# Retimed software pipeline: batch-1 and batch-2 preparation, down-weight sums, late weight sums and ScalarE order in the first pass

A Trainium2 kernel in raw Bass, reviewed for correctness before it was run.

## The reference

~~~python
import numpy as np
import jax
import jax.numpy as jnp
def _softmax(x, axis=-1):
    return jax.nn.softmax(x, axis=axis)
def _gelu(x):
    return jax.nn.gelu(x, approximate=True)
def _silu(x):
    return jax.nn.silu(x)
def _sigmoid(x):
    return jax.nn.sigmoid(x)
def _layernorm(x, axis=-1, eps=1e-05):
    m = jnp.mean(x, axis=axis, keepdims=True)
    v = jnp.var(x, axis=axis, keepdims=True)
    return (x - m) / jnp.sqrt(v + eps)
def _scatter_add(tgt, idx, src, axis=0):
    return tgt.at[idx].add(src)
def _segment_sum(src, seg, n):
    return jax.ops.segment_sum(src, seg, n)
kernel_name = 'mk_cond_seq_d1_seqx_r2_8b4419'
def setup_inputs(seed: int=0):
    np.random.seed(seed)
    _w = jnp.asarray
    def _rec_inputs():
        import jax
        import jax.numpy as jnp
        _rk = jax.random.key(seed)
        x = -0.0003929 + 0.9999 * jax.random.normal(jax.random.fold_in(_rk, 1), (4, 1024, 512), jnp.float32)
        _lenS = 1024 - jax.random.randint(jax.random.fold_in(_rk, 7), (4,), 0, max(1, 1024 // 4) + 1, jnp.int32)
        _lenS2 = 1024 - jax.random.randint(jax.random.fold_in(_rk, 8), (4,), 0, max(1, 1024 // 4) + 1, jnp.int32)
        cond_256 = -0.0209273 + 1.04763 * jax.random.normal(jax.random.fold_in(_rk, 11), (4, 128), jnp.float32)
        return (x, cond_256)
    x, cond_256 = _rec_inputs()
    def _L0_cond_setup():
        import jax, jax.numpy as jnp
        import numpy as np
        EPS = 1e-06
        def act_quant(x):
            scale = 127.0 / jnp.clip(jnp.max(jnp.abs(x), axis=-1, keepdims=True), 1e-05, None)
            return jnp.clip(jnp.round(x * scale), -128.0, 127.0) / scale
        def weight_quant(w):
            scale = 1.0 / jnp.clip(jnp.mean(jnp.abs(w)), 1e-05, None)
            return jnp.clip(jnp.round(w * scale), -1.0, 1.0) / scale
        key = jax.random.key(seed)
        k0, k1, k2, k3, k4 = jax.random.split(key, 5)
        B, S, D, FF, C = (4, 2048, 512, 2048, 128)
        return {'x': jax.random.normal(k0, (B, S, D), jnp.float32), 'cond': jax.random.normal(k1, (B, C), jnp.float32), 'norm_w': jax.random.normal(k2, (D, C), jnp.float32) * 0.02, 'up_w': jax.random.normal(k3, (2 * FF, D), jnp.float32) * 0.02, 'down_w': jax.random.normal(k4, (D, FF), jnp.float32) * 0.02}
    _L0_cond_all = _L0_cond_setup()
    _L0_cond_in = {k: v for k, v in _L0_cond_all.items() if k in ('norm_w', 'up_w', 'down_w')}
    del _L0_cond_all
    return {'x': x, 'cond_256': cond_256, 'L0_cond_norm_w': _L0_cond_in['norm_w'], 'L0_cond_up_w': _L0_cond_in['up_w'], 'L0_cond_down_w': _L0_cond_in['down_w']}
def reference(x, cond_256, L0_cond_norm_w, L0_cond_up_w, L0_cond_down_w):
    import jax
    import jax.numpy as jnp
    def _L0_cond_ref(x, cond, norm_w, up_w, down_w):
        import jax, jax.numpy as jnp
        import numpy as np
        EPS = 1e-06
        def act_quant(x):
            scale = 127.0 / jnp.clip(jnp.max(jnp.abs(x), axis=-1, keepdims=True), 1e-05, None)
            return jnp.clip(jnp.round(x * scale), -128.0, 127.0) / scale
        def weight_quant(w):
            scale = 1.0 / jnp.clip(jnp.mean(jnp.abs(w)), 1e-05, None)
            return jnp.clip(jnp.round(w * scale), -1.0, 1.0) / scale
        scale = cond @ norm_w.T + 1.0
        ms = jnp.mean(x * x, axis=-1, keepdims=True)
        h = x * (scale[:, None, :] * jax.lax.rsqrt(ms + EPS))
        u = h @ up_w.T
        val, gate = jnp.split(u, 2, axis=-1)
        h = val * jax.nn.gelu(gate, approximate=False)
        hq = h + jax.lax.stop_gradient(act_quant(h) - h)
        wq = down_w + jax.lax.stop_gradient(weight_quant(down_w) - down_w)
        y = hq @ wq.T
        return y + x
    x = _L0_cond_ref(x, cond_256, L0_cond_norm_w, L0_cond_up_w, L0_cond_down_w)
    return x
_drawn_inputs = setup_inputs
def setup_inputs(seed=0):
    import zlib
    import numpy as np
    out = dict(_drawn_inputs(seed))
    spreads = {}
    factors = {}
    for name, (base, spread) in spreads.items():
        noise = np.random.default_rng([zlib.crc32(name.encode()), seed]).standard_normal(out[name].shape)
        drawn = base * np.exp(spread * noise) if base else spread * noise
        out[name] = jnp.asarray(drawn.astype(out[name].dtype))
    for name, factor in factors.items():
        out[name] = (out[name] * factor).astype(out[name].dtype)
    return out
~~~

## The kernel before

This version passed the check below.

Parts that the change does not touch are left out, as marked.

~~~python
import math
from contextlib import ExitStack
import concourse.bass as bass
from concourse import mybir
P = 128
ALU = mybir.AluOpType
ACT = mybir.ActivationFunctionType
F32 = mybir.dt.float32
I32 = mybir.dt.int32
FP16 = mybir.dt.float16
BF16 = mybir.dt.bfloat16
AX = mybir.AxisListType
ROUND = 1.5 * 2.0 ** 23
EXPONENT = 0x7F800000
RSQRT_SEED = 0x5F3759DF
W_TOP = 2.0 ** 14
X_TOP = 2.0 ** 8
EPS = 1e-6
QMAX = 127.0
CLIP = 1e-5
OA21 = -1
OA22, OA11, OA12, OS3, OS1, OS2, OS4 = range(7)
XB11, XT1, XT2, XT3, XB21, XB22, XN4, XB12 = range(8)
NOP = 7
def bass_cond_norm_geglu_bitlinear(
# ... lines 26 to 33 left out
):
    T, D = x_rows.shape
    NB, _, cols = x_cols.shape
    C, B = cond_t.shape
    J = up_t.shape[0]
    KT = D // P
    TB = T // NB
    HB = TB // 2
    TT = TB // P
    WJ = 2 * KT * P
    WO = NOP * 2 * P
    WA = 4 * 2 * P
    WS = 4 * 2 * P
    WL = WA + WS
    PAD = 2 * P
    XO = NOP * 2 * HB
    PER_B = NB // B
    DC = WJ // D
    ND = J // DC
    NJ = NB * J
    LS = 4
    RS = 3
    NV = 3
    NG = 2
    assert C == P and TB == 512 and D == 512 and cols == KT * TB and J == 16 and WJ == DC * D and NB == 8
    x_rows = x_rows.rearrange("(b p i) d -> b p (i d)", p=P, i=TT)
    out = out.rearrange("(b p i) d -> b p (i d)", p=P, i=TT)
    S_TILES = 10
    SUM_AT = (3, 5, 6, 8, 9, 11, 12, 14, 17, 19, 31, 32, 35, 36, 39, 40)
    SUM_EARLY = 8
    def in_seven(n):
        return n >= 2 * J or J <= n < J + S_TILES
    def sevens(n):
        return n - 2 * J + S_TILES if n >= 2 * J else min(max(n - J, 0), S_TILES)
    def made(c):
        if c == 0:
            return (XB11, XB12, XB21, XB22)
        if c == 1:
            return (XB11, XB12, XT1, XT2, XT3, XB21, XB22, XN4)
        return (XB11, XT1, XT2, XT3, XB21, XB22, XN4)
    def made_before(c):
        return sum(len(made(k)) for k in range(c))
    def made_at(c, k):
        return made_before(c) + made(c).index(k) + 1
    Q_ORDER = [*range(2, J), 0, 1]
    Q_AT = {j: k for k, j in enumerate(Q_ORDER)}
    Q_FIRST = 3
    Q_COUNT = (2, 1, 1) * 4
    def h_home(b, j):
        return J + j if j < 2 and b % 2 == 1 else j
    with ExitStack() as ctx:
        def sb(name, shape, dt):
            return ctx.enter_context(nc.sbuf_tensor(name, shape, dt))
        def sem(name):
            return ctx.enter_context(nc.semaphore(name))
        lo_dram = nc.dram_tensor("w_lo_dram", [J, P, WL], FP16, kind="Internal").ap()
# ... lines 90 to 131 left out
        dequant = sb("dequant", [P, 2, TT], F32)
        d_sums = sb("d_sums", [P, ND], F32)
        d_sum = sb("d_sum", [P, 1], F32)
        d_one = sb("d_one", [P, 1], F32)
# ... lines 136 to 139 left out
        ps_v = ctx.enter_context(nc.psum_tensor("ps_v", [P, NV, TB], F32))
        ps_g = ctx.enter_context(nc.psum_tensor("ps_g", [P, NG, TB], F32))
        ps_y = ctx.enter_context(nc.psum_tensor("ps_y", [P, 2, TB], F32))
        ps_m = ctx.enter_context(nc.psum_tensor("ps_m", [P, TB], F32))
# ... lines 144 to 197 left out
        v2_ready = sem("v2_ready")
        val_ready = sem("val_ready")
        gate_ready = sem("gate_ready")
        g_ready = sem("g_ready")
        h_ready = sem("h_ready")
        h_abs_ready = sem("h_abs_ready")
        h_max_ready = sem("h_max_ready")
        max_rows = sem("max_rows")
        row_step = sem("row_step")
        scale_ready = sem("scale_ready")
        dequant_ready = sem("dequant_ready")
        scale_rows = sem("scale_rows")
        scaled_ready = sem("scaled_ready")
        q_ready = sem("q_ready")
        round_step = sem("round_step")
        q_act_ready = sem("q_act_ready")
        y_ready = sem("y_ready")
        y_done = sem("y_done")
        RS_STEPS = 11
        def spread_rs_at(c):
            return J // 2 + 1 if c == 1 else (c - 1) * J
        def rsqrt_at(c):
            return {1: 8, 2: 14, 3: J + 12, 4: 2 * J + 15}.get(c, (c - 2) * J + 11)
        def squares_at(c, i):
            return {1: 3, 2: 10, 3: J + 8, 4: 2 * J + 11}.get(c, (c - 2) * J + 6) + i
        def xs_tile(c, i):
            return (c - 1) * TT + i
        def y_tile(c, i):
            return c * TT + i
        def operand(k):
            return {
                XB11: xt[:, 0:2, 0:HB],
                XB12: xt[:, 0:2, HB:TB],
                XT1: ta[:],
                XT2: tb[:],
                XT3: xt[:, 0:2, HB:TB],
                XB21: xt[:, 2:4, 0:HB],
                XB22: xt[:, 2:4, HB:TB],
                XN4: ta[:],
            }[k]
        def x_at(c, k):
            if k == XB12:
                return (XT1 if c == 0 else XN4) * 2 * HB
            return ((c % 2) * NOP + k) * 2 * HB
        def wb(j):
            return PAD + j * WO
        def sum_tile(k):
            if k < SUM_EARLY:
                return w_lo[:, (k % LS) * WL + WA:(k % LS + 1) * WL]
            return xs[:, k % 2, :].bitcast(FP16)
        def sum_store(k):
            if k < SUM_EARLY:
                return sum_stored[k % LS], 16 * (k // LS + 1)
            return sum_stored[LS + k % 2], 16 * ((k - SUM_EARLY) // 2 + 1)
        block = ctx.enter_context(nc.Block())
        @block.sync
        def _(sp):
# ... lines 255 to 271 left out
            def load_lo(n):
# ... lines 273 to 279 left out
                if in_seven(n):
# ... lines 281 to 283 left out
                    sp.dma_start(w_lo[:, at + PAD:at + WL], lo_dram[j][:, PAD:WL]).then_inc(lo_loaded[n % LS], 16)
                else:
                    sp.dma_start(w_lo[:, at:at + WA], lo_dram[j][:, 0:WA]).then_inc(lo_loaded[n % LS], 16)
            def load_xt(c):
                if c >= 1:
                    sp.wait_ge(x_lo_ready, made_before(c) - (1 if c >= 2 else 0))
                sp.dma_start(xt[:].rearrange("p k n -> p (k n)"), x_cols[c]).then_inc(xt_loaded, 16)
            def load_xs(c, i):
# ... lines 292 to 294 left out
                if c in (3, 4) and i < 2:
                    stored, count = sum_store((SUM_EARLY if c == 3 else J - 2) + t % 2)
                    sp.wait_ge(stored, count)
                sp.dma_start(xs[:, t % 2, :], x_rows[c][:, i * D:(i + 1) * D]).then_inc(xs_loaded[t % 2], 16)
# ... lines 299 to 301 left out
            def store_late(k):
# ... lines 303 to 305 left out
                sp.dma_start(out[c][:, i * D:(i + 1) * D], res_late[k]).then_inc(late_stored, 16)
            def load_res(c, i):
                u = y_tile(c, i)
                if u >= 2:
                    sp.wait_ge(y_stored[u % 2], 16 * (u // 2))
                else:
                    sp.wait_ge(dw_ready, J)
                sp.dma_start(res[:, u % 2, :], x_rows[c][:, i * D:(i + 1) * D]).then_inc(res_loaded[u % 2], 16)
            def store_y(c, i):
                u = y_tile(c, i)
                sp.wait_ge(y_done, u + 1)
                sp.dma_start(out[c][:, i * D:(i + 1) * D], res[:, u % 2, :]).then_inc(y_stored[u % 2], 16)
            def load_down_sum(k):
                if k >= 4:
                    sp.wait_ge(d_summed, k - 3)
# ... lines 321 to 324 left out
                if k >= 6:
                    sp.wait_ge(dw_ready, k - 5)
                sp.dma_start(down_raw[k % 6], down_t[:, k * D:(k + 1) * D]).then_inc(down_loaded[k % 6], 16)
            sp.dma_start(cond_sb, cond_t).then_inc(consts_loaded, 16)
            sp.dma_start(norm_sb, norm_t).then_inc(consts_loaded, 16)
            sp.dma_start(xs_first, x_rows[0]).then_inc(xs_first_loaded, 16)
            load_up(0)
            load_xt(0)
            load_up(1)
            load_up(2)
            load_xs(1, 0)
            load_xs(1, 1)
            for n in range(NJ):
                b, j = divmod(n, J)
                if b == 0:
                    if j + RS < J:
                        load_up(j + RS)
                    store_lo(j)
                    if j == 1:
                        load_xt(1)
                    if 9 <= j < 13:
                        load_down_sum(j - 9)
                for k in range(J):
                    if n == max(SUM_AT[k] - (3 if k < S_TILES else 2), 0):
                        load_sum(k)
                    if n == SUM_AT[k] + 2:
                        store_sum(k)
                if J - 2 <= n < J + 2:
                    load_down_sum(n - J + 6)
                for k in range(J):
                    if n == (J + 2 if k < 2 else J + 5 if k < 6 else J + 3 + k // 2):
                        load_down(k)
                if j == 0 and 1 <= b < NB - 1:
                    load_xt(b + 1)
                for c in range(1, NB):
                    for i in range(TT):
                        if xs_tile(c, i) >= 2 and n == squares_at(c, i) - 1:
                            load_xs(c, i)
                if b >= 1 and j in (13, 14):
                    load_res(b - 1, j - 13)
                if b >= 2 and j < 4:
                    if j in (1, 2):
                        load_res(b - 2, j + 1)
                    store_y(b - 2, j)
                if b == NB - 1 and j in (4, 5, 6):
                    if j == 4:
                        sp.wait_ge(x_lo_ready, made_before(NB))
                    load_late(2 * (j - 4))
                    load_late(2 * (j - 4) + 1)
                if n + 3 >= J and n + 3 < NJ:
                    load_lo(n + 3)
            store_y(NB - 2, 0)
            store_y(NB - 2, 1)
            for k in range(6):
                store_late(k)
            for k in range(2):
                sp.wait_ge(y_stored[k], (NB * TT - 6) // 2 * 16)
            sp.wait_ge(late_stored, 6 * 16)
        @block.tensor
        def _(pe):
            met = set()
            def product(n, op, xop, bank, half, start=False):
# ... lines 387 to 392 left out
                for kt in range(2):
# ... lines 394 to 401 left out
                    last = pe.matmul(to, w_lo[:, wl:wl + P], hi, start=False, stop=(kt == 1), skip_group_check=True)
                return last
            def direct_first(n):
                b, j = divmod(n, J)
                if b == 0:
                    pe.wait_ge(w_ready, j + 1)
                else:
                    pe.wait_ge(lo_loaded[n % LS], 16 * ((n - J) // LS + 1))
                    pe.wait_ge(a21_kept, 1)
                if n >= NV:
                    pe.wait_ge(h_ready, n - NV + 1)
                product(n, OA21, XB11, ps_v[:, n % NV, :], 0, start=True)
                product(n, OA21, XB12, ps_v[:, n % NV, :], 1)
                if n >= NG:
                    pe.wait_ge(g_ready, n - NG + 1)
                product(n, OA11, XB11, ps_g[:, n % NG, :], 0, start=True)
                product(n, OA11, XB12, ps_g[:, n % NG, :], 1)
            def direct_second(n):
                product(n, OA12, XB21, ps_g[:, n % NG, :], 0)
                product(n, OA12, XB22, ps_g[:, n % NG, :], 1).then_inc(gate_ready, 1)
                product(n, OA22, XB21, ps_v[:, n % NV, :], 0)
                product(n, OA22, XB22, ps_v[:, n % NV, :], 1).then_inc(val_ready, 1)
            def first_pair(n):
                pe.wait_ge(lo_loaded[n % LS], 16 * ((n - J) // LS + 1))
# ... lines 426 to 429 left out
                bank = ps_v[:, n % NV, :]
                product(n, OA11, XB11, bank, 0, start=True)
                product(n, OS1, XT1, bank, 1).then_inc(pair_ready, 1)
            def second(n):
                pe.wait_ge(pair_copied, 2 * (sevens(n) + 1))
                product(n, OS2, XT2, ps_v[:, n % NV, :], 0).then_inc(u2_ready, 1)
            def third(n):
                pe.wait_ge(g_seeded, sevens(n) + 1)
                product(n, OS3, XT3, ps_v[:, n % NV, :], 0).then_inc(u3_ready, 1)
            def gates(n):
                bank = ps_g[:, n % NG, :]
                product(n, OA12, XB21, bank, 0)
                product(n, OS4, XB22, bank, 1).then_inc(gate_ready, 1)
            def fourth(n):
                pe.wait_ge(v2_ready, sevens(n) + 1)
                product(n, OA22, XN4, ps_v[:, n % NV, :], 0).then_inc(val_ready, 1)
            def turn(k, column):
                return pe.transpose(ps_y[:, 1, k * P:(k + 1) * P], column.to_broadcast([P, P]), ident[:])
            def turn_peak(j):
                pe.wait_ge(w_clamped, j + 1)
# ... lines 450 to 496 left out
            for n in range(NJ + 1):
                b, j = divmod(n, J)
                seven, seven_before = n < NJ and in_seven(n), n >= 1 and in_seven(n - 1)
                if seven:
                    first_pair(n)
                elif n < NJ:
                    direct_first(n)
                if seven_before:
                    third(n - 1)
                    gates(n - 1)
                if seven:
                    second(n)
                if seven_before:
                    fourth(n - 1)
                if n < NJ and not seven:
                    direct_second(n)
                if b == 0 and j + 2 < J:
                    turn_peak(j + 2)
                if n == NJ:
                    break
                if n == J + 3:
                    pe.wait_ge(d_sum_ready, 1)
                    turn(3, d_sum[:]).then_inc(d_rows, 1)
                if 1 <= b and j == 2:
                    spread_scale(b - 1)
                for c in range(1, NB):
                    if n == spread_rs_at(c):
                        spread_rs(c)
                if b >= 2 and j < 3:
                    down(b - 2, j + 1)
                if b >= 1 and j == J - 1:
                    down(b - 1, 0)
                if 1 <= b and j == 1:
                    turn_max(b - 1)
            down(NB - 2, 1)
            turn_max(NB - 1)
            down(NB - 2, 2)
            spread_scale(NB - 1)
            down(NB - 2, 3)
            banks = [ps_v[:, 0, :], ps_v[:, 1, :], ps_v[:, 2, :], ps_g[:, 0, :]]
            def last_down(j, i):
                return pe.matmul(banks[i], q_last[:, j * TB + i * P:j * TB + (i + 1) * P],
                                 dw[:, j * D:(j + 1) * D], start=(j == 0), stop=(j == J - 1))
            def quantized(j):
                if j % 2 == 0:
                    pe.wait_ge(q_ready, (NB - 1) * J + j // 2 + 1)
                else:
                    pe.wait_ge(q_act_ready, (j + 1) // 2)
            for j in range(J - 4):
# ... lines 546 to 555 left out
        def _(act):
            def copies(n):
# ... lines 558 to 562 left out
                act.copy(p5[:, sevens(n) % 2, :], ps_v[:, n % NV, HB:TB]).then_inc(pair_copied, 1)
            def gelu(n):
                act.wait_ge(gate_ready, n + 1)
                if n < J:
# ... lines 567 to 576 left out
            def square(c, i):
                if i == 0 and c >= 1:
                    act.wait_ge(rs_ready, c)
                if c == 0:
                    act.wait_ge(xs_first_loaded, 16)
                    tile, done = xs_first[:, i * D:(i + 1) * D], sumsq_first
                else:
                    t = xs_tile(c, i)
                    act.wait_ge(xs_loaded[t % 2], 16 * (t // 2 + 1))
                    tile, done = xs[:, t % 2, :], sumsq_ready
                act.activation(tile, tile, ACT.Square, accum_out=sumsq[:, i:i + 1]).then_inc(done, 1)
            def high(c, k):
                if k in (XB11, XB12):
                    act.wait_ge(xn_ready, c * KT + 2)
                elif k in (XB21, XB22):
                    act.wait_ge(xn_ready, c * KT + 4)
                else:
                    act.wait_ge(t_ready, (c - 1) * 4 + {XT1: 1, XT2: 2, XT3: 3, XN4: 4}[k])
                if c >= 2:
                    act.wait_ge(val_ready, 2 * J if (c, k) == (2, XN4) else (c - 1) * J)
                at = x_at(c, k)
                act.copy(x_hi[:, at:at + 2 * HB].rearrange("p (a n) -> p a n", a=2), operand(k)).then_inc(x_hi_ready, 1)
            def weight_bound(j):
                act.wait_ge(up_loaded[j % RS], (j // RS + 1) * 16)
                if j >= 2:
                    act.wait_ge(w_rows, j - 1)
                act.activation(junk[j % 2], raw[j % RS], ACT.Abs,
                               accum_out=peak[:, j % 2:j % 2 + 1]).then_inc(w_peak, 1)
            def weight_high(j):
                act.wait_ge(w_scaled, j + 1)
                act.activation(w_hi[:, wb(j) - PAD:wb(j) - PAD + WA], raw[j % RS], ACT.Copy,
# ... lines 608 to 612 left out
            def sum_high(k):
                if k == S_TILES - 1:
                    act.wait_ge(a21_kept, 1)
                act.wait_ge(s_step, 4 * (k + 1))
                act.wait_ge(val_ready, k + 2 if k < S_TILES else J + min(k + 2, J))
                act.activation(w_hi[:, wb(k) + WA - PAD:wb(k) + WO], sums[:, (k % 2) * WS:(k % 2 + 1) * WS], ACT.Copy,
                               scale=w_scale[:, k:k + 1]).then_inc(ws_hi_ready, 1)
            def sum_down(k):
                act.wait_ge(down_sum_loaded[k % 4], (k // 4 + 1) * 16)
                if k >= 2:
                    act.wait_ge(d_summed, k - 1)
                act.activation(junk[k % 2], down_sum_raw[k % 4], ACT.Abs,
                               accum_out=d_sums[:, k:k + 1]).then_inc(d_summed, 1)
            def low_down(k):
                act.wait_ge(d_pass, 2 * k + 2)
                act.activation(dw[:, k * D:(k + 1) * D], down_raw[k % 6], ACT.Copy, bias=-ROUND).then_inc(dw_ready, 1)
            square(0, 0)
            square(0, 1)
            weight_bound(0)
            weight_bound(1)
            weight_high(0)
            high(0, XB11)
            high(0, XB12)
            high(0, XB21)
            high(0, XB22)
            for n in range(NJ + 2):
                b, j = divmod(n, J)
                if n < NJ and in_seven(n):
                    copies(n)
                if b == 0 and n >= 1:
                    gelu(n - 1)
                if n >= 2:
                    absolute(n - 2)
                if 1 <= n < NJ + 1 and b >= 1:
                    gelu(n - 1)
                if b == 0:
                    if j + 1 < J:
                        weight_high(j + 1)
                    if j + 2 < J:
                        weight_bound(j + 2)
                    if j == 12:
                        high(1, XB11)
                        high(1, XB12)
                        high(1, XT1)
                        high(1, XT2)
                    if j == 13:
                        high(1, XT3)
                        high(1, XB21)
                    if j == 14:
                        high(1, XB22)
                        high(1, XN4)
                if n == 2 * J:
                    high(2, XN4)
                if n == J:
                    keep_a21()
                for k in range(J):
                    if n == SUM_AT[k]:
                        sum_high(k)
                if 1 <= b < NB - 1:
                    if j == 2:
                        high(b + 1, XB11)
                        high(b + 1, XT1)
                        high(b + 1, XT2)
                        high(b + 1, XT3)
                    if j == 3:
                        high(b + 1, XB21)
                        high(b + 1, XB22)
                        if b >= 2:
                            high(b + 1, XN4)
                for c in range(1, NB):
                    for i in range(TT):
                        if n == squares_at(c, i):
                            square(c, i)
                if J + 5 <= n < J + 13:
                    low_down(2 * (n - J - 5))
                    low_down(2 * (n - J - 5) + 1)
                if J - 2 <= n < J + 2:
                    sum_down(2 * (n - J + 2))
                    sum_down(2 * (n - J + 2) + 1)
            for j in range(1, J, 2):
                at = h_home(NB - 1, j) * TB
                act.wait_ge(scaled_ready, (NB - 1) * J + j + 1)
                act.activation(h[:, at:at + TB], h[:, at:at + TB], ACT.Copy, bias=ROUND).then_inc(round_step, 1)
                act.wait_ge(round_step, (j + 1) // 2)
                act.activation(q_last[:, j * TB:(j + 1) * TB], h[:, at:at + TB], ACT.Copy,
                               bias=-ROUND).then_inc(q_act_ready, 1)
        @block.gpsimd
        def _(pool):
            pool.memset(ident[:], 0.0).then_inc(ident_ready, 1)
            pool.wait_ge(ident_ready, 1)
            pool.affine_select(out=ident[:], in_=ident[:], compare_op=ALU.not_equal, fill=1.0, base=0,
                               pattern=[[-1, P]], channel_multiplier=1).then_inc(ident_ready, 1)
            def sum_weights(k):
                a21, a22, a11, a12 = [sums[:, (k % 2) * WS + i * 2 * P:(k % 2) * WS + (i + 1) * 2 * P] for i in range(4)]
                pool.wait_ge(sum_loaded[k % 2], (k // 2 + 1) * 16)
                pool.tensor_tensor(a22, a21, a22, ALU.add).then_inc(s_step, 1)
                pool.wait_ge(s_step, 4 * k + 1)
                pool.tensor_tensor(a21, a11, a21, ALU.subtract).then_inc(s_step, 1)
                pool.wait_ge(s_step, 4 * k + 2)
# ... lines 712 to 721 left out
                    pool.wait_ge(cs_step, 5)
                pool.tensor_scalar(w_unscale[:, j:j + 1], p2[:, j % 2:j % 2 + 1], cs_unscale[:], None,
                                   ALU.mult).then_inc(w_unscaled, 1)
            def quantize_down(k):
                part = down_raw[k % 6]
                pool.wait_ge(down_loaded[k % 6], (k // 6 + 1) * 16)
                pool.tensor_scalar(part, part, d_scale[:], ROUND, ALU.mult, ALU.add).then_inc(d_pass, 1)
                pool.wait_ge(d_pass, 2 * k + 1)
                pool.tensor_scalar(part, part, ROUND + 1.0, ROUND - 1.0, ALU.min, ALU.max).then_inc(d_pass, 1)
            weight_clamp(0)
            weight_clamp(1)
            weight_unscale(0)
            for n in range(SUM_AT[-1]):
                if n + 1 < J:
                    weight_unscale(n + 1)
                if n + 2 < J:
                    weight_clamp(n + 2)
                for k in range(J):
                    if n + 1 == SUM_AT[k]:
                        sum_weights(k)
                if n == J + 4:
                    pool.wait_ge(d_scale_ready, 1)
                    for k in range(J):
                        quantize_down(k)
        @block.vector
        def _(dve):
            def power_of_two(slot, step, count, top, scale):
                a, p = peak_all[:, slot:slot + 1], p2[:, slot:slot + 1]
                dve.wait_ge(step, count)
                dve.tensor_scalar(p.bitcast(I32), a.bitcast(I32), EXPONENT, None, ALU.bitwise_and).then_inc(step, 1)
                dve.wait_ge(step, count + 1)
                return dve.tensor_scalar(scale.bitcast(I32), p.bitcast(I32), -1.0,
                                         float((254 << 23) + int(math.log2(top)) * (1 << 23)), ALU.mult, ALU.add)
            def weight_scale(j):
                slot = j % 2
                dve.wait_ge(w_rows, j + 1)
                dve.tensor_reduce(peak_all[:, slot:slot + 1], ps_y[:, 1, slot * P:(slot + 1) * P], AX.X,
                                  ALU.max).then_inc(w_step, 1)
                if j >= 2:
                    dve.wait_ge(w_unscaled, j - 1)
                power_of_two(slot, w_step, 2 * j + 1, W_TOP, w_scale[:, j:j + 1]).then_inc(w_scaled, 1)
# ... lines 763 to 771 left out
            def sum_low(k):
# ... lines 773 to 776 left out
                if k >= SUM_EARLY:
                    dve.wait_ge(sumsq_ready, 2 * TT if k < S_TILES else 3 * TT)
                if k >= SUM_EARLY + 2:
                    stored, count = sum_store(k - 2)
# ... lines 781 to 784 left out
            def rsqrt(c):
                base = c * RS_STEPS
                if c == 0:
                    dve.wait_ge(sumsq_first, TT)
                else:
                    dve.wait_ge(sumsq_ready, c * TT)
                if c >= 1:
# ... lines 792 to 800 left out
                for k in range(3):
# ... lines 802 to 808 left out
                    if k < 2:
                        last.then_inc(rs_step, 1)
                        dve.wait_ge(rs_step, base + 3 * k + 6)
                    else:
                        last.then_inc(rs_ready, 1)
            def norm(c, kt):
                dve.wait_ge(rs_rows, c + 1)
                dve.wait_ge(xt_loaded, (c + 1) * 16)
                at = kt * B + c // PER_B
                dve.scalar_tensor_tensor(out=xt[:, kt, :], in0=xt[:, kt, :], scalar=cs[:, at:at + 1], in1=ps_m[:],
                                         op0=ALU.mult, op1=ALU.mult).then_inc(xn_ready, 1)
            def difference(c, k):
                before = (c - 1) * 4
                if k == XT1:
                    dve.wait_ge(xn_ready, c * KT + 2)
                    dve.tensor_tensor(ta[:], xt[:, 0:2, HB:TB], xt[:, 0:2, 0:HB], ALU.subtract).then_inc(t_ready, 1)
                elif k == XT2:
                    dve.wait_ge(xn_ready, c * KT + 4)
                    dve.wait_ge(t_ready, before + 1)
                    dve.tensor_tensor(tb[:], xt[:, 2:4, HB:TB], ta[:], ALU.subtract).then_inc(t_ready, 1)
                elif k == XT3:
                    dve.wait_ge(t_ready, before + 1)
                    if c == 1:
                        dve.wait_ge(x_lo_ready, made_at(c, XB12))
                    dve.tensor_tensor(xt[:, 0:2, HB:TB], xt[:, 2:4, HB:TB], xt[:, 0:2, HB:TB],
                                      ALU.subtract).then_inc(t_ready, 1)
                else:
                    dve.wait_ge(t_ready, before + 2)
                    dve.wait_ge(x_lo_ready, made_at(c, XT1))
                    dve.tensor_tensor(ta[:], xt[:, 2:4, 0:HB], tb[:], ALU.subtract).then_inc(t_ready, 1)
            def low(c, k):
                at = x_at(c, k)
                dve.wait_ge(x_hi_ready, made_at(c, k))
# ... lines 842 to 864 left out
            def peak_of(n):
                b, j = divmod(n, J)
                dve.wait_ge(h_abs_ready, n + 1)
                if j == 0:
                    if b >= 1:
                        dve.wait_ge(max_rows, b)
                    dve.tensor_copy(h_max[:], g[:, n % 3, :]).then_inc(h_max_ready, 1)
                else:
                    dve.wait_ge(h_max_ready, n)
                    dve.tensor_tensor(h_max[:], g[:, n % 3, :], h_max[:], ALU.max).then_inc(h_max_ready, 1)
# ... lines 875 to 893 left out
            def rounded(b, j, to):
                at = h_home(b, j) * TB
                dve.wait_ge(scaled_ready, b * J + (Q_AT[j] if b < NB - 1 else j) + 1)
                if 1 <= b < NB - 1:
                    dve.wait_ge(y_ready, b * TT)
                dve.tensor_scalar(to[:, j * TB:(j + 1) * TB], h[:, at:at + TB], ROUND, ROUND, ALU.add,
                                  ALU.subtract).then_inc(q_ready, 1)
            def residual(b, i, bank):
# ... lines 902 to 905 left out
                if late >= 0:
                    dve.wait_ge(late_loaded[late], 16)
                    tile = res_late[late]
                else:
                    dve.wait_ge(res_loaded[u % 2], 16 * (u // 2 + 1))
                    tile = res[:, u % 2, :]
# ... lines 912 to 933 left out
            weight_scale(0)
            norm(0, 0)
            norm(0, 1)
            weight_low(0)
            low(0, XB11)
            low(0, XB12)
            norm(0, 2)
            norm(0, 3)
            low(0, XB21)
            low(0, XB22)
            for n in range(NJ + 2):
                b, j = divmod(n, J)
                if 1 <= b < NB and j == 2:
                    row_scales(b - 1)
                if b == 0 and j + 1 < J:
                    weight_scale(j + 1)
                if n >= 2:
                    hidden(n - 2)
                if b == 0:
                    for k in range(J):
                        if n == SUM_AT[k] + 1:
                            sum_low(k)
                    if j + 1 < J:
                        weight_low(j + 1)
                if 1 <= n < NJ + 1 and in_seven(n - 1):
                    second_val(n - 1)
                if n >= 2:
                    peak_of(n - 2)
                if b >= 2 and j < 4 and n < NJ:
                    residual(b - 2, j, ps_y[:, j % 2, :])
                k = j - Q_FIRST
                tiles = []
                if 1 <= b < NB and 0 <= k < len(Q_COUNT):
                    tiles = Q_ORDER[sum(Q_COUNT[:k]):sum(Q_COUNT[:k + 1])]
                for t in tiles:
                    scaled(b - 1, t)
                if n < NJ and in_seven(n):
                    seed_gate(n)
                for t in tiles:
                    rounded(b - 1, t, q)
                if b == 0:
                    if j == 10:
                        norm(1, 0)
                        norm(1, 1)
                    if j == 11:
                        norm(1, 2)
                        norm(1, 3)
                    if j == 12:
                        difference(1, XT1)
                        difference(1, XT2)
                        low(1, XB11)
                        low(1, XB12)
                    if j == 13:
                        difference(1, XT3)
                        low(1, XT1)
                    if j == 14:
                        difference(1, XN4)
                        low(1, XT2)
                        low(1, XT3)
                    if j == 15:
                        low(1, XB21)
                        low(1, XB22)
                        low(1, XN4)
                if n == 2 * J:
                    low(2, XN4)
                for k in range(J):
                    if b >= 1 and n == SUM_AT[k] + 1:
                        sum_low(k)
                if b == 1 and j == 2:
                    dve.wait_ge(d_summed, ND)
                    dve.tensor_reduce(d_sum[:], d_sums[:], AX.X, ALU.add).then_inc(d_sum_ready, 1)
                if b == 1 and j == 4:
                    dve.wait_ge(d_rows, 1)
                    dve.tensor_copy(d_one[:], ps_y[:, 1, 3 * P:3 * P + 1]).then_inc(d_step, 1)
                    dve.wait_ge(d_step, 1)
                    dve.tensor_scalar(ps_y[:, 1, 3 * P:4 * P], ps_y[:, 1, 3 * P:4 * P], d_one[:], None,
                                      ALU.subtract).then_inc(d_step, 1)
                    dve.wait_ge(d_step, 2)
                    dve.tensor_reduce(d_total[:], ps_y[:, 1, 3 * P:4 * P], AX.X, ALU.add).then_inc(d_step, 1)
                    dve.wait_ge(d_step, 3)
                    dve.scalar_tensor_tensor(out=d_total[:], in0=d_one[:], scalar=float(P), in1=d_total[:],
                                             op0=ALU.mult, op1=ALU.add).then_inc(d_step, 1)
                    dve.wait_ge(d_step, 4)
                    dve.tensor_scalar(d_mean[:], d_total[:], 1.0 / (J * P * D), CLIP, ALU.mult,
                                      ALU.max).then_inc(d_step, 1)
                    dve.wait_ge(d_step, 5)
                    dve.reciprocal(d_scale[:], d_mean[:]).then_inc(d_scale_ready, 1)
                if 1 <= b < NB and j == 5:
                    row_dequant(b - 1)
                if 1 <= b < NB - 1:
                    if j == 1:
                        for kt in range(KT):
                            norm(b + 1, kt)
                    if j == 2:
                        difference(b + 1, XT1)
                        difference(b + 1, XT2)
                        low(b + 1, XB11)
                        difference(b + 1, XT3)
                        low(b + 1, XT1)
                        difference(b + 1, XN4)
                    if j == 15:
                        for k in (XT2, XT3, XB21, XB22):
                            low(b + 1, k)
                        if b >= 2:
                            low(b + 1, XN4)
                for c in range(1, NB):
                    if n == rsqrt_at(c):
                        rsqrt(c)
            residual(NB - 2, 0, ps_y[:, 0, :])
            row_scales(NB - 1)
            row_dequant(NB - 1)
# ... lines 1045 to 1056 left out
def kernel(x, cond_256, L0_cond_norm_w, L0_cond_up_w, L0_cond_down_w):
# ... lines 1058 to 1064 left out
    FF = down.shape[1]
    TB, KT, J = 512, D // 128, FF // 128
# ... lines 1067 to 1077 left out
    for name, a in laid.items():
        a = _np.ascontiguousarray(a)
        arrays[f"in_{name}_dram"] = a
        args.append(nc.dram_tensor(f"in_{name}_dram", a.shape, _mybir.dt.from_np(a.dtype), kind="ExternalInput").ap())
    args.append(nc.dram_tensor("out_0_dram", rows.shape, _mybir.dt.float32, kind="ExternalOutput").ap())
    bass_cond_norm_geglu_bitlinear(nc, *args)
    r = _run(nc, [arrays], core_ids=[0])
    return r.results[0]["out_0_dram"].reshape(x.shape)
~~~

## The change

The change spreads preparation work more evenly over the first pass. Batch 1's squares, rsqrt, norms, differences and high/low splits start a few trips earlier, and batch 2's scale spread and norm move up by one trip. The absolute sums of the down weight are taken one per trip from trip 11 instead of in pairs from trip 14, with the mean, quantising and cast steps shifted to match. ScalarE now issues the next tile's weight work before the GELU so that the weight chain runs ahead, and the last six weight sums move one trip later.

~~~diff
--- before.py
+++ after.py
@@ -58,9 +58,9 @@
     assert C == P and TB == 512 and D == 512 and cols == KT * TB and J == 16 and WJ == DC * D and NB == 8
     x_rows = x_rows.rearrange("(b p i) d -> b p (i d)", p=P, i=TT)
     out = out.rearrange("(b p i) d -> b p (i d)", p=P, i=TT)
     S_TILES = 10
-    SUM_AT = (3, 5, 6, 8, 9, 11, 12, 14, 17, 19, 31, 32, 35, 36, 39, 40)
+    SUM_AT = (3, 5, 6, 8, 9, 11, 12, 14, 17, 19, 32, 33, 36, 37, 40, 41)
     SUM_EARLY = 8
     def in_seven(n):
         return n >= 2 * J or J <= n < J + S_TILES
     def sevens(n):
@@ -214,13 +214,13 @@
         y_ready = sem("y_ready")
         y_done = sem("y_done")
         RS_STEPS = 11
         def spread_rs_at(c):
-            return J // 2 + 1 if c == 1 else (c - 1) * J
+            return {1: 6, 2: J - 1}.get(c, (c - 1) * J)
         def rsqrt_at(c):
-            return {1: 8, 2: 14, 3: J + 12, 4: 2 * J + 15}.get(c, (c - 2) * J + 11)
+            return {1: 5, 2: 14, 3: J + 12, 4: 2 * J + 15}.get(c, (c - 2) * J + 11)
         def squares_at(c, i):
-            return {1: 3, 2: 10, 3: J + 8, 4: 2 * J + 11}.get(c, (c - 2) * J + 6) + i
+            return {1: 1, 2: 9, 3: J + 8, 4: 2 * J + 11}.get(c, (c - 2) * J + 6) + i
         def xs_tile(c, i):
             return (c - 1) * TT + i
         def y_tile(c, i):
             return c * TT + i
@@ -341,28 +341,27 @@
                         load_up(j + RS)
                     store_lo(j)
                     if j == 1:
                         load_xt(1)
-                    if 9 <= j < 13:
-                        load_down_sum(j - 9)
                 for k in range(J):
                     if n == max(SUM_AT[k] - (3 if k < S_TILES else 2), 0):
                         load_sum(k)
                     if n == SUM_AT[k] + 2:
                         store_sum(k)
-                if J - 2 <= n < J + 2:
-                    load_down_sum(n - J + 6)
+                for k in range(ND):
+                    if n == (7 + k if k < 4 else 9 + k):
+                        load_down_sum(k)
                 for k in range(J):
-                    if n == (J + 2 if k < 2 else J + 5 if k < 6 else J + 3 + k // 2):
+                    if n == (J + 2 if k < 2 else J + 5 if k < 6 else J + 4 + k // 2):
                         load_down(k)
                 if j == 0 and 1 <= b < NB - 1:
                     load_xt(b + 1)
                 for c in range(1, NB):
                     for i in range(TT):
                         if xs_tile(c, i) >= 2 and n == squares_at(c, i) - 1:
                             load_xs(c, i)
-                if b >= 1 and j in (13, 14):
-                    load_res(b - 1, j - 13)
+                if b >= 1 and j in (14, 15):
+                    load_res(b - 1, j - 14)
                 if b >= 2 and j < 4:
                     if j in (1, 2):
                         load_res(b - 2, j + 1)
                     store_y(b - 2, j)
@@ -513,9 +512,9 @@
                 if b == 0 and j + 2 < J:
                     turn_peak(j + 2)
                 if n == NJ:
                     break
-                if n == J + 3:
+                if n == J + 4:
                     pe.wait_ge(d_sum_ready, 1)
                     turn(3, d_sum[:]).then_inc(d_rows, 1)
                 if 1 <= b and j == 2:
                     spread_scale(b - 1)
@@ -638,29 +637,32 @@
             for n in range(NJ + 2):
                 b, j = divmod(n, J)
                 if n < NJ and in_seven(n):
                     copies(n)
-                if b == 0 and n >= 1:
-                    gelu(n - 1)
+                if b == 0:
+                    if j + 1 < J:
+                        weight_high(j + 1)
+                    if j + 2 < J:
+                        weight_bound(j + 2)
+                    if n >= 1:
+                        gelu(n - 1)
                 if n >= 2:
                     absolute(n - 2)
                 if 1 <= n < NJ + 1 and b >= 1:
                     gelu(n - 1)
                 if b == 0:
-                    if j + 1 < J:
-                        weight_high(j + 1)
-                    if j + 2 < J:
-                        weight_bound(j + 2)
-                    if j == 12:
+                    if j == 9:
                         high(1, XB11)
                         high(1, XB12)
+                    if j == 10:
                         high(1, XT1)
                         high(1, XT2)
-                    if j == 13:
+                    if j == 11:
                         high(1, XT3)
                         high(1, XB21)
-                    if j == 14:
+                    if j == 12:
                         high(1, XB22)
+                    if j == 13:
                         high(1, XN4)
                 if n == 2 * J:
                     high(2, XN4)
                 if n == J:
@@ -682,14 +684,13 @@
                 for c in range(1, NB):
                     for i in range(TT):
                         if n == squares_at(c, i):
                             square(c, i)
-                if J + 5 <= n < J + 13:
-                    low_down(2 * (n - J - 5))
-                    low_down(2 * (n - J - 5) + 1)
-                if J - 2 <= n < J + 2:
-                    sum_down(2 * (n - J + 2))
-                    sum_down(2 * (n - J + 2) + 1)
+                if 11 <= n < 11 + ND:
+                    sum_down(n - 11)
+                if J + 6 <= n < J + 14:
+                    low_down(2 * (n - J - 6))
+                    low_down(2 * (n - J - 6) + 1)
             for j in range(1, J, 2):
                 at = h_home(NB - 1, j) * TB
                 act.wait_ge(scaled_ready, (NB - 1) * J + j + 1)
                 act.activation(h[:, at:at + TB], h[:, at:at + TB], ACT.Copy, bias=ROUND).then_inc(round_step, 1)
@@ -738,9 +739,9 @@
                     weight_clamp(n + 2)
                 for k in range(J):
                     if n + 1 == SUM_AT[k]:
                         sum_weights(k)
-                if n == J + 4:
+                if n == J + 5:
                     pool.wait_ge(d_scale_ready, 1)
                     for k in range(J):
                         quantize_down(k)
         @block.vector
@@ -954,8 +955,33 @@
                         if n == SUM_AT[k] + 1:
                             sum_low(k)
                     if j + 1 < J:
                         weight_low(j + 1)
+                    if j == 7:
+                        norm(1, 0)
+                        norm(1, 1)
+                    if j == 8:
+                        norm(1, 2)
+                        norm(1, 3)
+                    if j == 9:
+                        difference(1, XT1)
+                        difference(1, XT2)
+                    if j == 10:
+                        low(1, XB11)
+                        low(1, XB12)
+                    if j == 11:
+                        difference(1, XT3)
+                        low(1, XT1)
+                    if j == 12:
+                        difference(1, XN4)
+                        low(1, XT2)
+                    if j == 13:
+                        low(1, XT3)
+                        low(1, XB21)
+                    if j == 14:
+                        low(1, XB22)
+                    if j == 15:
+                        low(1, XN4)
                 if 1 <= n < NJ + 1 and in_seven(n - 1):
                     second_val(n - 1)
                 if n >= 2:
                     peak_of(n - 2)
@@ -970,40 +996,17 @@
                 if n < NJ and in_seven(n):
                     seed_gate(n)
                 for t in tiles:
                     rounded(b - 1, t, q)
-                if b == 0:
-                    if j == 10:
-                        norm(1, 0)
-                        norm(1, 1)
-                    if j == 11:
-                        norm(1, 2)
-                        norm(1, 3)
-                    if j == 12:
-                        difference(1, XT1)
-                        difference(1, XT2)
-                        low(1, XB11)
-                        low(1, XB12)
-                    if j == 13:
-                        difference(1, XT3)
-                        low(1, XT1)
-                    if j == 14:
-                        difference(1, XN4)
-                        low(1, XT2)
-                        low(1, XT3)
-                    if j == 15:
-                        low(1, XB21)
-                        low(1, XB22)
-                        low(1, XN4)
                 if n == 2 * J:
                     low(2, XN4)
                 for k in range(J):
                     if b >= 1 and n == SUM_AT[k] + 1:
                         sum_low(k)
-                if b == 1 and j == 2:
+                if b == 1 and j == 3:
                     dve.wait_ge(d_summed, ND)
                     dve.tensor_reduce(d_sum[:], d_sums[:], AX.X, ALU.add).then_inc(d_sum_ready, 1)
-                if b == 1 and j == 4:
+                if b == 1 and j == 5:
                     dve.wait_ge(d_rows, 1)
                     dve.tensor_copy(d_one[:], ps_y[:, 1, 3 * P:3 * P + 1]).then_inc(d_step, 1)
                     dve.wait_ge(d_step, 1)
                     dve.tensor_scalar(ps_y[:, 1, 3 * P:4 * P], ps_y[:, 1, 3 * P:4 * P], d_one[:], None,
@@ -1020,9 +1023,9 @@
                     dve.reciprocal(d_scale[:], d_mean[:]).then_inc(d_scale_ready, 1)
                 if 1 <= b < NB and j == 5:
                     row_dequant(b - 1)
                 if 1 <= b < NB - 1:
-                    if j == 1:
+                    if j == (0 if b == 1 else 1):
                         for kt in range(KT):
                             norm(b + 1, kt)
                     if j == 2:
                         difference(b + 1, XT1)
~~~

## The check

The check is the build for the chip, then a run in the instruction-level simulator with its race detector on. The run must end, and the outputs must be finite and agree with the reference within bounds. The ways it can end:

A. it passes
B. a data race: two accesses to the same memory (SBUF, PSUM or DRAM) that nothing orders, a PSUM bank conflict among them
C. a semaphore race: a wait that different increments can meet, or an increment or clear that is not ordered with a wait and can change what the wait sees
D. deadlock or hang: instructions wait on each other for ever, whether the build finds the cycle, the simulator stops, or the run times out
E. NaN or inf turns up in an output or on the way
F. wrong values: finite, but they differ from the reference by more than the check allows
G. a read of memory that was never written or still holds another tile's data, or an access out of bounds
H. the build refuses the kernel: no space, an operand or instruction that the hardware rules do not allow, or a check of the builder such as low-precision accumulation
I. the chip stops the program with an error

## The review, before the run

Constants used: J=16, TT=4, ND=8, RS=3. Trips are counted by `n`.

**Operand splits for batch 1.** `made(1)` fixes the order XB11, XB12, XT1, XT2, XT3, XB21, XB22, XN4. ScalarE makes them on trips 9, 9, 10, 10, 11, 11, 12, 13. VectorE makes the lows on 10, 10, 11, 12, 13, 13, 14, 15. The order is kept and every low trails its high, so `made_at` counts hold. XT3 overwrites `xt[:, 0:2, HB:TB]` at trip 11, after `x_lo_ready` reaches 6. XN4 reuses `ta` at 12, after count 7. `load_xt(2)` waits for 11, which is reached at trip 14. Safe.

**rsqrt and spread.** The chain is squares(1) on 1–4, `rsqrt(1)` on 5, `spread_rs(1)` on 6, norm on 7 and 8. For batch 2 it is squares on 9–12, rsqrt 14, spread 15, norm 16. Within this chain, each stage depends only on stages of earlier trips. No cycle.

**ScalarE reorder.** `weight_high(j + 1)` needs VectorE to finish trip j-1. That trip needs ScalarE only through its own trip j-1. No deadlock.

**Late sums.** `store_sum(14)` and `store_sum(15)` fall on trips 42 and 43, the same trips as `load_xs(4, 0)` and `load_xs(4, 1)`. The stores come first in the sync loop, and the waits of 64 can be met. `load_lo` for tile 15 is on trip 44, after its store. Safe.

**Down path.** Loads on 7–10 and 13–16 feed `sum_down` on 11–18. The sum is taken on VectorE trip 19, the turn on PE trip 20, the mean on 21, and casts run on 22–29. `load_res` starts at 30 and waits for `dw_ready` 16. In trip 21 the mean is still computed before `row_dequant(0)`. Safe as visible.

**`junk`: the doubtful place.** Both `weight_bound(j)` and `sum_down(k)` write the two-slot scratch: `act.activation(junk[j % 2], raw[j % RS], ACT.Abs,` and `act.activation(junk[k % 2], down_sum_raw[k % 4], ACT.Abs,`.

- Within one function, reuse is guarded. `sum_down` has `act.wait_ge(d_summed, k - 1)`, and `weight_bound` has `act.wait_ge(w_rows, j - 1)`.
- The first wait has no purpose but ordering two ScalarE writes of one slot, because `d_sums` uses a fresh column each time.
- `difference` likewise waits on VectorE's own `x_lo_ready` before overwriting. The kernel treats issue order on one engine as insufficient.

Before the change, `sum_down(0)` was on trip 14, after the last `weight_bound(15)` on trip 13. `weight_high(15)`, also on trip 14, waited for `w_scaled` 16. That proves both bounds complete, so the two users never interleaved.

Now they do:

- Trip 11 ends with `sum_down(0)`, writing `junk[0]`. Trip 12 runs `weight_high(13)`, then `weight_bound(14)`, which also writes `junk[0]`.
- Trip 12 ends with `sum_down(1)`, writing `junk[1]`. Trip 13 runs `weight_bound(15)`, which also writes `junk[1]`.

The waits before `weight_bound(14)` are `w_scaled` 14, `up_loaded[2]` 80 and `w_rows` 13.

- `w_scaled` 14 goes back to `weight_bound(13)`, which was issued before `sum_down(0)`.
- `w_rows` 13 goes back to `weight_bound(12)`.
- `load_up(14)` is issued on sync trip 11. The first `d_summed` wait on sync is in `load_down_sum(4)`, on trip 13.

None of them shows `sum_down(0)` finished. The pair for `junk[1]` is open in the same way. The reverse direction is closed: `sum_down(0)` follows `weight_high(12)`, which proves `weight_bound(12)` done.

The scratch values are never read in the visible code, so results would not change. The race detector should still see two unordered writes to the same SBUF bytes. If it accepts write-after-write in issue order on ScalarE, the version passes.

A smaller doubt concerns VectorE's `d_summed` wait. It moved from trip 18 to the end of trip 19, after the first `rounded` writes of `q`. This matters only if scratch shares space with `q`, and that code is not shown.

**Numerics.** The arithmetic is unchanged.

Least trusted: `junk` between `sum_down(0)`/`sum_down(1)` and `weight_bound(14)`/`weight_bound(15)`.

Chances: A 27%, B 64%, C 2%, D 3%, E 0.5%, F 2%, G 1%, H 0.3%, I 0.2%.

Forecast: B.

## The result

The version failed with a data race.

~~~text
RaceCondition: Single-core race (core 0)
WRITE(q) without proper synchronization with prior op WRITE(q) which is Activation instruction #74, but this WRITE is only synchronized with Activation instructions through #69.
Prior Instruction I-7908 : ACT Activation wait:S[down_sum_loaded0]>=16 out=[dt.bfloat16@q_set+6144:[[8192, 128], [1, 1024]], dt.float32@d_sums_set:[[8, 128], [1, 1]]] in=[dt.float32@dw_set:[[4096, 128], [1, 1024]], 0, 1, 0] func=ActivationFunctionType.Abs  update:S[d_summed]++1
Current Instruction I-7913 : ACT Activation wait:S[w_rows]>=13 out=[dt.bfloat16@q_set+6144:[[8192, 128], [1, 1024]], dt.float32@peak_set:[[3, 128], [1, 1]]] in=[dt.float32@q_set+2048:[[4096, 128], [1, 1024]], 0, 1, 0] func=ActivationFunctionType.Abs  update:S[w_peak]++1
~~~

## The repair

A later version passed the same check. Against the failing version:

~~~diff
--- before.py
+++ after.py
@@ -314,19 +314,21 @@
             def store_y(c, i):
                 u = y_tile(c, i)
                 sp.wait_ge(y_done, u + 1)
                 sp.dma_start(out[c][:, i * D:(i + 1) * D], res[:, u % 2, :]).then_inc(y_stored[u % 2], 16)
             def load_down_sum(k):
                 if k >= 4:
                     sp.wait_ge(d_summed, k - 3)
                 sp.dma_start(down_sum_raw[k % 4], down_t[:, k * WJ:(k + 1) * WJ]).then_inc(down_sum_loaded[k % 4], 16)
             def load_down(k):
-                if 2 <= k < 6:
+                if k < 2:
+                    sp.wait_ge(d_summed, ND)
+                elif k < 6:
                     sp.wait_ge(ws_ready, S_TILES)
                 if k >= 6:
                     sp.wait_ge(dw_ready, k - 5)
                 sp.dma_start(down_raw[k % 6], down_t[:, k * D:(k + 1) * D]).then_inc(down_loaded[k % 6], 16)
             sp.dma_start(cond_sb, cond_t).then_inc(consts_loaded, 16)
             sp.dma_start(norm_sb, norm_t).then_inc(consts_loaded, 16)
             sp.dma_start(xs_first, x_rows[0]).then_inc(xs_first_loaded, 16)
             load_up(0)
             load_xt(0)
@@ -345,19 +347,19 @@
                 for k in range(J):
                     if n == max(SUM_AT[k] - (3 if k < S_TILES else 2), 0):
                         load_sum(k)
                     if n == SUM_AT[k] + 2:
                         store_sum(k)
                 for k in range(ND):
                     if n == (7 + k if k < 4 else 9 + k):
                         load_down_sum(k)
                 for k in range(J):
-                    if n == (J + 2 if k < 2 else J + 5 if k < 6 else J + 4 + k // 2):
+                    if n == (J + 4 if k < 2 else J + 5 if k < 6 else J + 4 + k // 2):
                         load_down(k)
                 if j == 0 and 1 <= b < NB - 1:
                     load_xt(b + 1)
                 for c in range(1, NB):
                     for i in range(TT):
                         if xs_tile(c, i) >= 2 and n == squares_at(c, i) - 1:
                             load_xs(c, i)
                 if b >= 1 and j in (14, 15):
                     load_res(b - 1, j - 14)
@@ -614,19 +616,19 @@
                     act.wait_ge(a21_kept, 1)
                 act.wait_ge(s_step, 4 * (k + 1))
                 act.wait_ge(val_ready, k + 2 if k < S_TILES else J + min(k + 2, J))
                 act.activation(w_hi[:, wb(k) + WA - PAD:wb(k) + WO], sums[:, (k % 2) * WS:(k % 2 + 1) * WS], ACT.Copy,
                                scale=w_scale[:, k:k + 1]).then_inc(ws_hi_ready, 1)
             def sum_down(k):
                 act.wait_ge(down_sum_loaded[k % 4], (k // 4 + 1) * 16)
                 if k >= 2:
                     act.wait_ge(d_summed, k - 1)
-                act.activation(junk[k % 2], down_sum_raw[k % 4], ACT.Abs,
+                act.activation(res[:, k % 2, :].bitcast(BF16), down_sum_raw[k % 4], ACT.Abs,
                                accum_out=d_sums[:, k:k + 1]).then_inc(d_summed, 1)
             def low_down(k):
                 act.wait_ge(d_pass, 2 * k + 2)
                 act.activation(dw[:, k * D:(k + 1) * D], down_raw[k % 6], ACT.Copy, bias=-ROUND).then_inc(dw_ready, 1)
             square(0, 0)
             square(0, 1)
             weight_bound(0)
             weight_bound(1)
             weight_high(0)
~~~

## Which parts matter

Each of these was run through the same check:

- only the part of the repair at lines 323 to 323 (from `if 2 <= k < 6:`) of the failing version: failed with a data race, as before
- only the part of the repair at lines 354 to 354 (from `if n == (J + 2 if k < 2 else J + 5 if k < 6 else J + 4 + k // 2):`) of the failing version: failed with a data race, as before
- only the part of the repair at lines 623 to 623 (from `act.activation(junk[k % 2], down_sum_raw[k % 4], ACT.Abs,`) of the failing version: failed with a data race ("RaceCondition: Single-core race (core 0) / WRITE(res) without proper synchronization with prior op WRITE(res) which is Activation instruction #108, but this WRITE is only synchronized with Activation instructions through #104. The current op is SDMA packets on HWDGE queue of SP (qSPDynamicHW) engines 0,1,2,3,4,5,6,7,8,9,10,11,12,13,14,15 (#77 on engine 0). / Prior Instruction I-7998 : ACT Activation wait:S[d_summed]>=5 out=[dt.bfloat16@res_set:[[2048, 128], [1, 1024]], dt.float32@d_sums_set+6:[[8, 128], [1, 1]]] in=[dt.float32@dw_set+2048:[[4096, 128], [")
- the repair without its part at lines 323 to 323 (from `if 2 <= k < 6:`) of the failing version: passed the check
- the repair without its part at lines 354 to 354 (from `if n == (J + 2 if k < 2 else J + 5 if k < 6 else J + 4 + k // 2):`) of the failing version: passed the check
- the repair without its part at lines 623 to 623 (from `act.activation(junk[k % 2], down_sum_raw[k % 4], ACT.Abs,`) of the failing version: failed with a data race, as before

## Why

**The fault.** The trip move placed one ScalarE scratch buffer in use by two functions at once. `weight_bound` writes `act.activation(junk[j % 2], raw[j % RS], ACT.Abs,` and `sum_down` writes `act.activation(junk[k % 2], down_sum_raw[k % 4], ACT.Abs,`. Each guards its own reuse of a slot, with `act.wait_ge(w_rows, j - 1)` and `act.wait_ge(d_summed, k - 1)`. Neither waits for the other function.

The new line `if 11 <= n < 11 + ND:` puts `sum_down(0)` last in ScalarE trip 11. Trip 12 then runs `weight_high(13)` and `weight_bound(14)`. The indices 0 of `sum_down` and 14 of `weight_bound` are even, so both write `junk[0]`.

**Reading the message.** The prior instruction waits for `down_sum_loaded0` and writes column 0 of `d_sums`, so it is `sum_down(0)`. The current one waits for `w_rows` at 13, and j - 1 = 13 gives `weight_bound(14)`. Both write `q_set+6144`, 1024 bf16 elements, so `junk[0]` lies inside the storage of `q`.

**Why the known point is #69.** Counting back from #74, the printed order in trip 11 is:
- #73 `square(2, 2)`
- #72 `sum_high(5)`
- #71 `high(1, XB21)`
- #70 `high(1, XT3)`
- #69 the end of `absolute(9)`

Before `weight_bound(14)`, `weight_high(13)` waits for `w_scaled` at 14. VectorE raises that early in its trip 12. In its trip 11 it had run `peak_of(9)`, which waits for `h_abs_ready` at 10. The count fits: the wait proves ScalarE through `absolute(9)` and nothing after it.

Before the change, `sum_down(0)` ran on trip 14, after `weight_bound(15)` on trip 13. `weight_high(15)`, which came first, waited for `w_scaled` at 16. All bounds were therefore known complete.

**The repair.** The line that removes this race moves `sum_down`'s scratch output to `res[:, k % 2, :].bitcast(BF16)`. The two functions then share no scratch bytes. Without it the other two parts fail as before, alone or together.

That line alone exposes another race. `sum_down(6)` (wait of 5, column 6, slot 0) writes `res`, and a sync-queue DMA then writes `res`. `load_down(0)` fits: it had no wait for k < 2 and was issued on trip 18. If so, `down_raw[0]` lies in `res`; the declaration is left out. `load_res` fits less well, because its first wait, `dw_ready` at J, already lies behind `d_summed` at ND.

Either companion closes this second race, as the runs show:
- `sp.wait_ge(d_summed, ND)` orders the DMA directly after all eight sums.
- Moving the load to `J + 4` relies on waits the sync engine performs in between. `load_lo` waiting on `val_ready` is a plausible route, but those lines are left out.

With both present, one is redundant for this check. The repair is a cure: the scratch outputs are separated, and the newly shared bytes are ordered by a semaphore.

**Not settled.** The pair `sum_down(1)` and `weight_bound(15)` on `junk[1]` has the same shape, but no message names it. A wait on `d_summed` in `weight_bound` may be another cure; it was not run.

## On a chip

Probably only the checker objects: both writes put values in a scratch slot, no printed line reads those values, and the results go to `d_sums` and `peak` through `accum_out`. This rests on the printed code, and on the Trainium skill's PSUM page, which calls the ScalarE queue strict FIFO; no measurement of two overlapping ScalarE writes to SBUF is shown.

## The review in hindsight

The review named the buffer, both writers, the trips and the letter. The deciding step was asking what each wait before `weight_bound(14)` proves, together with noticing that the old schedule kept the two users of `junk` apart through `w_scaled` at 16.

One step was incomplete: "`w_scaled` 14 goes back to `weight_bound(13)`". By VectorE's order that wait also carries `peak_of(9)`'s wait, so it reaches `absolute(9)`, later in trip 11. That is still before `sum_down(0)`, so the conclusion held, but the furthest point should have been computed.

The side doubt about scratch sharing space with `q` was well placed. The message shows that it does, at elements 6144 to 7167. For slot 0 the doubt closes: trip 19 rounds tiles 2 and 3, elements 1024 to 2047, before the `d_summed` wait.

## What to carry to other kernels

When work moves to another trip, list every scratch output it writes, including ones nobody reads, and find the other writers and readers of the same bytes. Waits that order each function against itself need not order it against the other; an order between two functions that came from the old schedule can disappear with the move. The detector here asks for proof even between two writes of ScalarE. Moving the scratch elsewhere needs the same check against the new home's other users: the single-line move raced with a DMA until a wait or a later issue was added.
